# A change to a kernel

A Trainium2 kernel in raw Bass. Each change is traced through the code before it is run; then its result is given, and at the end why.

## The inputs

From the reference program:

~~~python
kernel_name = 'mk_seq_preln_d1_jaxref_r8_59a183'
~~~

The reference program's inputs, by name, type and shape:

~~~text
L0_attn_x: float32 [8, 512, 128]
L0_attn_qkv_w: float32 [128, 16, 192]
L0_attn_qkv_b: float32 [16, 192]
L0_attn_out_w: float32 [16, 64, 128]
L0_attn_out_b: float32 [128]
L0_ffn_Wqkv: float32 [6, 128, 3072]
L0_ffn_q_scale: float32 [6, 64]
L0_ffn_k_scale: float32 [6, 64]
L0_ffn_Wo: float32 [6, 1024, 128]
L0_ffn_ln_g: float32 [6, 128]
L0_ffn_ln_b: float32 [6, 128]
L0_ffn_W1: float32 [6, 128, 682]
L0_ffn_b1: float32 [6, 682]
L0_ffn_W2: float32 [6, 341, 128]
L0_ffn_b2: float32 [6, 128]
~~~

## The kernel

This version passes the check below. Parts that the changes do not touch are left out, as marked.

~~~python
from contextlib import ExitStack
import numpy as np
import concourse.bass as bass
from concourse import mybir
ALU = mybir.AluOpType
ACT = mybir.ActivationFunctionType
AX_X = mybir.AxisListType.X
F32 = mybir.dt.float32
BF16 = mybir.dt.bfloat16
P = 128
BATCH, SEQ, E = 8, 512, 128
HEADS, D = 16, 64
INNER = HEADS * D
PAIRS = HEADS // 2
QTILES = SEQ // P
# ... lines 16 to 18 left out
HCH = -(-DIM_INNER // P)
# ... lines 20 to 22 left out
MASKED = -1e30
# ... lines 24 to 28 left out
GROUPS = HEADS // 4
STEPS = GROUPS * KTILES
QK_CHUNKS = 4
# ... lines 32 to 34 left out
A_STEPS = HEADS * QTILES
# ... lines 36 to 40 left out
V_AT = {6: (0, 2), 7: (0, 3), 8: (0, 4), 13: (1, 0), 16: (1, 1)}
# ... lines 42 to 46 left out
def rotary_constants():
# ... lines 48 to 54 left out
    scale = base_scale[None, :] ** power[:, None]
# ... lines 56 to 60 left out
def mask_constants():
    d = np.arange(P)[:, None] - np.arange(P)[None, :]
    causal = np.where(d >= 0, 0.0, MASKED).astype(np.float32)
    band = np.where((d >= 0) & (d <= WINDOW), 0.0, MASKED).astype(np.float32)
    return causal, np.tile(band, (1, 4))
N_CONST = 4 + 2 + 2 + 6 + 1 + 2 + 2 * HCH + 1
WL_DMAS = 16 * (2 + HCH)
def build(nc, T, out, depth=DEPTH):
    ITEMS = depth * BATCH
    with ExitStack() as ctx:
# ... lines 71 to 76 left out
        YB = SEQ + 1
        yT = sb("yT", [P, BATCH * YB])
        w_qkv = sb("w_qkv", [P, 2, 3 * INNER])
        w_out = sb("w_out", [P, PAIRS, E])
        w1 = sb("w1", [P, 2 * DIM_INNER])
        w2 = sb("w2", [P, HCH, E])
        qT = sb("qT", [P, PAIRS, SEQ])
        kT = sb("kT", [P, PAIRS, SEQ])
# ... lines 85 to 91 stand in the diff
        sq = sb("sq", [P, 2, 512])
        prob = sb("prob", [P, 4, 512])
        probT = sb("probT", [P, 4, 4, P])
        hidden = sb("hidden", [P, HCH, SEQ])
        start = attnT[:].rearrange("p c q -> p (c q)")
        base_c = start[:, 0:512].rearrange("p (r t d) -> p r t d", r=2, t=QTILES)
        base_s = start[:, 512:1024].rearrange("p (r t d) -> p r t d", r=2, t=QTILES)
        scale_d = start[:, 1024:1024 + 2 * DEPTH * D].rearrange("p (r c) -> p r c", r=2)
        scale_sw = start[:, 2048:2048 + 2 * DEPTH * D].rearrange("p (r c) -> p r c", r=2)
        tab_c = sb("tab_c", [P, DEPTH, 2, QTILES, D])
        tab_s = sb("tab_s", [P, DEPTH, 2, QTILES, D])
        identf = sb("identf", [P, P])
        identb = sb("identb", [P, P], BF16)
        causal = sb("causal", [P, P], BF16)
        band = sb("band", [P, 4 * P], BF16)
        mean_w = sb("mean_w", [P, P])
        eps_c = sb("eps_c", [P, 1])
        lift_c = sb("lift_c", [P, 1])
        bq = sb("bq", [P, PAIRS])
        bk = sb("bk", [P, PAIRS])
        bv = sb("bv", [P, PAIRS])
        b_out = sb("b_out", [P, 1])
        ln_gb = sb("ln_gb", [P, 2, DEPTH])
        b1 = sb("b1", [P, 2, HCH, DEPTH])
        b2 = sb("b2", [P, DEPTH])
# ... lines 117 to 122 stand in the diff
        nm = sb("nm", [P, 4 * STEPS])
        rs = sb("rs", [P, 4 * STEPS])
        ri = sb("ri", [P, 4 * STEPS])
        x_tok = probT[:, 0]
        pj = [psum(f"pj{i}") for i in range(2)]
        pt = psum("pt")
        px = psum("px")
        ps = [psum(f"ps{i}") for i in range(2)]
# ... lines 131 to 137 stand in the diff
            gate_mm gate_out a_mm gelu prod w2_mm y2 tabs
            aq_mm aq_out ak_mm ak_out av_mm av_out a_scored a_maxed a_exped a_recip a_norm a_turned
            a_pt_even a_pt_odd a_pv a_o_out a_wo y0 fin_add fin_turned fin_out stored""".split()
        S = {k: sem(k) for k in names}
        block = ctx.enter_context(nc.Block())
        def first(n):
            return isinstance(n, int) and n == 0
        def second(n):
# ... lines 146 to 151 stand in the diff
                sp.dma_start(x_tok[:], T["x"][0].rearrange("(t p) e -> p t e", p=P)).then_inc(S["x_in"], 16)
                c = S["const_in"]
                sp.dma_start(identf[:], T["ident"]).then_inc(c, 16)
                sp.dma_start(mask_f, T["masks"]).then_inc(c, 16)
                for j in range(3):
                    sp.dma_start(w_qkv[:, 0, j * INNER:(j + 1) * INNER].rearrange("e (h d) -> e h d", d=D),
                                 T["a_qkv_w"][:, :, j * D:(j + 1) * D]).then_inc(S["wa_in"], 16)
                sp.dma_start(w_out[:], T["a_out_w"].rearrange("(c two) d e -> (two d) c e", two=2)).then_inc(S["wa_in"], 16)
                qkv_b = T["a_qkv_b"].rearrange("(c two) (j d) -> j two d c", two=2, j=3)
                for j, dst in enumerate((bq, bk, bv)):
                    for two in range(2):
                        sp.dma_start(dst[two * D:(two + 1) * D, :], qkv_b[j, two]).then_inc(c, 16)
                sp.dma_start(b_out[:], T["a_out_b"].unsqueeze(1)).then_inc(c, 16)
# ... lines 165 to 167 left out
                for r, name in enumerate(("q_scale", "k_scale")):
                    flat = T[name].rearrange("l d -> (l d)").unsqueeze(0).to_broadcast([P, DEPTH * D])
# ... lines 170 to 174 left out
                        lo = ag * DIM_INNER + i * P
                        sp.dma_start(b1[0:HROWS[i], ag, i], T["b1"][:, lo:lo + HROWS[i]].rearrange("l e -> e l")).then_inc(c, 16)
                sp.dma_start(b2[:], T["b2"].rearrange("l e -> e l")).then_inc(c, 16)
                sp.dma_start(w_qkv[:, 1], T["Wqkv"][0]).then_inc(S["wq_in"], 16)
# ... lines 179 to 187 stand in the diff
                    sp.dma_start(w1[:], T["W1"][bass.ds(l, 1)].rearrange("o e c -> e (o c)")).then_inc(S["wl_in"], 16)
                    for i in range(HCH):
                        sp.dma_start(w2[0:HROWS[i], i], T["W2"][bass.ds(l, 1), i * P:i * P + HROWS[i]].rearrange("o p e -> p (o e)")).then_inc(S["wl_in"], 16)
                sp.wait_ge(S["a_wo"], BATCH)
                load_rest(0)
                if depth > 1:
                    sp.wait_ge(S["qk_mm"], 1)
                    sp.dma_start(w_qkv[:, 0], T["Wqkv"][1]).then_inc(S["wq_in"], 16)
                if depth > 2:
                    with sp.Fori(1, depth - 1) as l:
                        sp.wait_ge(S["qk_mm"], l * (BATCH * QK_PER_ITEM) + 1)
                        sp.dma_start(w_qkv[:, bass.ds(l % 2, 1)], T["Wqkv"][bass.ds(l + 1, 1)].rearrange("o e c -> e o c")).then_inc(S["wq_in"], 16)
                        sp.wait_ge(S["w2_mm"], l * BATCH)
                        load_rest(l)
# ... lines 202 to 208 stand in the diff
                    sp.wait_ge(S["fin_add"], b)
                    sp.dma_start(xs[:], T["x1"][bass.ds(b, 1)].rearrange("o e s -> e (o s)")).then_inc(S["x1_in"], 16)
                    sp.wait_ge(S["fin_out"], b)
                    sp.dma_start(out[bass.ds(b - 1, 1)].rearrange("o (t p) e -> p (o t) e", p=P), x_tok[:]).then_inc(S["stored"], 16)
                sp.wait_ge(S["fin_out"], BATCH)
                sp.dma_start(out[BATCH - 1].rearrange("(t p) e -> p t e", p=P), x_tok[:]).then_inc(S["stored"], 16)
# ... lines 215 to 302 stand in the diff
                    pe.wait_ge(S["wq_in"], 16 * (n // BATCH) + 16)
                if t == 0 and c < 2:
                    if not first(n):
                        pe.wait_ge(S["v_out"], n * V_PER_ITEM - 1 + c)
                elif t == 1:
                    pe.wait_ge(S["v_out"], n * V_PER_ITEM + 1 + c)
                else:
                    pe.wait_ge(S["rotated"], n * QK_PER_ITEM + t * QK_CHUNKS + c - 1)
                pe.matmul(pj[c % 2][:], xs[:, t * P:(t + 1) * P], w_qkv[:, bass.ds((n // BATCH + 1) % 2, 1), c * 512:(c + 1) * 512].rearrange("p o c -> p (o c)"),
                          start=True, stop=True).then_inc(S["qk_mm"], 1)
            def project_v(n, kt):
                for g in range(2):
                    if kt < 3:
                        before = {0: QK_CHUNKS, 1: QK_CHUNKS + 2, 2: 4 * QK_CHUNKS}[kt]
                        pe.wait_ge(S["rotated"], n * QK_PER_ITEM + before - 1 + g)
                    else:
                        pe.wait_ge(S["v_out"], n * V_PER_ITEM + 2 * kt - 1 + g)
                    lo = 2 * INNER + g * 512
                    pe.matmul(pj[g][:], xs[:, kt * KT_STEP:kt * KT_STEP + P], w_qkv[:, bass.ds((n // BATCH + 1) % 2, 1), lo:lo + 512].rearrange("p o c -> p (o c)"),
                              start=True, stop=True).then_inc(S["v_mm"], 1)
# ... lines 323 to 332 left out
            def score(n, i):
                kt, g = divmod(i, GROUPS)
                if g == 0 and kt < QTILES:
                    pe.wait_ge(S["tqk_out"], n * QK_PER_ITEM + (kt + 1) * QK_CHUNKS)
                if not (first(n) and i < 2):
                    pe.wait_ge(S["exped"], n * STEPS + i - 1)
                pe.matmul(ps[i % 2][:], identb[:], band[:], start=True, stop=False, skip_group_check=True)
                r0 = kt * KT_STEP
                for j in range(4):
                    c, r = PAIRS // 2 * (g // 2) + j, (g % 2) * D
                    m = pe.matmul(ps[i % 2][:, j * P:(j + 1) * P], qT[r:r + D, c, r0:r0 + P], kT[r:r + D, c, r0:r0 + P],
                                  start=False, stop=True, skip_group_check=True)
                m.then_inc(S["scored"], 1)
            def turn(n, i):
                pe.wait_ge(S["pnorm"], n * STEPS + i + 1)
                if not (first(n) and i == 0):
                    pe.wait_ge(S["pt_out"], n * STEPS + i)
                for j in range(4):
                    m = pe.transpose(pt[:, j * P:(j + 1) * P], prob[:, i % 4, j * P:(j + 1) * P], identf[:])
                m.then_inc(S["pturned"], 1)
            def weigh(n, i):
                late = 1 - i % 2
                n, k = at(n, i - late)
                kt, g = divmod(k, GROUPS)
                if not late:
                    pe.wait_ge(S["pt_out"], n * STEPS + k + 1)
                    if g == 1:
                        pe.wait_ge(S["v_out"], n * V_PER_ITEM + 2 * kt + 2)
                    if not (first(n) and k == 1):
                        pe.wait_ge(S["o_out"], n * O_PER_ITEM + k // 2)
                c0 = 0 if kt == 0 else WINDOW
                for j in range(2 * late, 2 * late + 2):
                    for r in range(2):
                        h = 2 * (PAIRS // 2 * (g // 2) + j) + r
                        m = pe.matmul(pa[r * D:(r + 1) * D, j * P + c0:(j + 1) * P],
                                      V[:, kt, h * D:(h + 1) * D], probT[:, (k - 1 + r) % 4, j, c0:P],
                                      start=True, stop=True, skip_group_check=True)
                if late:
                    m.then_inc(S["pv_done"], 1)
            def project_out(n, c):
                if c == 0:
                    pe.wait_ge(S["wl_in"], (n // BATCH + 1) * WL_DMAS)
# ... lines 375 to 381 left out
            def ffn_gate(n, i):
                if i == 0:
                    pe.wait_ge(S["ln_done"], n + BATCH + 1)
# ... lines 385 to 387 left out
                pe.matmul(pf[0:HROWS[i], :], w1[:, lo:lo + HROWS[i]], xn[:], start=True, stop=True).then_inc(S["gate_mm"], 1)
            def ffn_up(n, i):
# ... lines 390 to 393 left out
                pe.matmul(pf[0:HROWS[i], :], w1[:, i * P:i * P + HROWS[i]], xn[:], start=True, stop=True).then_inc(S["a_mm"], 1)
            def ffn_down(n, i):
                if i == 0:
                    pe.wait_ge(S["prod"], n * HCH + HCH)
                m = pe.matmul(pf[:], w2[0:HROWS[i], i], hidden[0:HROWS[i], i], start=(i == 0), stop=(i == HCH - 1))
                if i == HCH - 1:
                    m.then_inc(S["w2_mm"], 1)
            def ffn_share(n, i, half):
                k = 2 * i + half
# ... lines 403 to 408 stand in the diff
                if k in (21, 23, 25):
                    ffn_gate(n - 1, k // 2 - 10)
                if k in (27, 30, 32):
# ... lines 412 to 414 left out
            def item(n, before=True, after=True):
                def is_on(table, i):
                    return i in table and (after or not table[i][0])
                for i in range(STEPS):
# ... lines 419 to 426 left out
                    if is_on(V_AT, i) and both:
                        o, kt = V_AT[i]
# ... lines 429 to 438 left out
                    if is_on(V_AT, i) and not both:
                        o, kt = V_AT[i]
# ... lines 441 to 463 left out
            weigh(last, STEPS - 2)
            weigh(last, STEPS - 1)
            weigh(ITEMS, 0)
# ... lines 467 to 469 left out
            with pe.Fori(1, BATCH + 1) as b:
                pe.wait_ge(S["fin_add"], b)
                for t in range(QTILES):
                    m = pe.transpose(px[:, t * P:(t + 1) * P], xin[:, t * P:(t + 1) * P], identf[:])
# ... lines 474 to 489 stand in the diff
            dve.tensor_copy(causal[:], mask_f[:, 0:P])
            dve.tensor_scalar(bq[:], bq[:], 1.0 / 8.0, None, ALU.mult)
            for r in range(2):
                v = scale_d[:, r].rearrange("p (l s j) -> p l s j", s=2, j=D // 2)
                dve.tensor_copy(scale_sw[:, r].rearrange("p (l s j) -> p l s j", s=2, j=D // 2), v[:, :, ::-1, :])
            dve.tensor_copy(band[:], mask_f[:, P:5 * P]).then_inc(S["consts"], 1)
            dve.wait_ge(S["consts"], 1)
            for l in range(depth):
                for r in range(2):
                    sd = scale_d[:, r, l * D:(l + 1) * D].unsqueeze(1).to_broadcast([P, QTILES, D])
                    ss = scale_sw[:, r, l * D:(l + 1) * D].unsqueeze(1).to_broadcast([P, QTILES, D])
# ... lines 501 to 541 stand in the diff
                else:
                    dve.wait_ge(S["v_mm"], n * V_PER_ITEM)
                shifted((n % BATCH) * YB, xs, S["xs_ok"])
            def rotate(n, t, c):
# ... lines 546 to 549 left out
                dve.tensor_reduce(n2[:, t % 2, 8 * c:8 * c + 8], sq[:, c % 2].rearrange("p (h d) -> p h d", d=D),
                                  AX_X, ALU.add).then_inc(S["summed"], 1)
# ... lines 552 to 558 left out
                dve.tensor_tensor(rot_s[:, c % 2].rearrange("p (h s j) -> p h s j", s=2, j=D // 2),
                                  swapped, ts, ALU.mult).then_inc(S["rotated"], 1)
# ... lines 561 to 563 left out
            def normalise(n, t):
# ... lines 565 to 567 left out
                dve.tensor_tensor(v, v, rn[:, t % 2, 0:HEADS].unsqueeze(2).to_broadcast([P, HEADS, D]), ALU.mult).then_inc(S["q_normed"], 1)
            def row_max(n, i):
                dve.wait_ge(S["scored"], n * STEPS + i + 1)
                dve.tensor_reduce(nm[:, 4 * i:4 * i + 4], ps[i % 2][:].rearrange("p (h k) -> p h k", h=4),
                                  AX_X, ALU.max, negate=True).then_inc(S["maxed"], 1)
            def inverse_sum(n, i):
                dve.wait_ge(S["exped"], n * STEPS + i + 1)
                dve.reciprocal(ri[:, 4 * i:4 * i + 4], rs[:, 4 * i:4 * i + 4]).then_inc(S["recipd"], 1)
            def copy_turned(n, i):
                dve.wait_ge(S["pturned"], n * STEPS + i + 1)
                if not (first(n) and i < 4):
                    dve.wait_ge(S["pv_done"], n * (STEPS // 2) + i // 2 - 1)
                dve.tensor_copy(probT[:, i % 4], pt[:].rearrange("p (h q) -> p h q", h=4)).then_inc(S["pt_out"], 1)
            def y_of(n):
                return yT[:, bass.ds((n % BATCH) * YB + 1, SEQ)]
            def add_attention(n):
                dve.wait_ge(S["wo_half"], 2 * n + 2)
                dve.tensor_tensor(y_of(n), y_of(n), pf[:], ALU.add).then_inc(S["y1"], 1)
# ... lines 586 to 592 stand in the diff
                dve.wait_ge(S["ln_rstd"], n + 2 * BATCH + 1)
                dve.tensor_tensor(xn[:], xn[:], rstd[:], ALU.mult).then_inc(S["ln_scaled"], 1)
                dve.wait_ge(S["ln_scaled"], n + 1)
                dve.tensor_scalar(xn[:], xn[:], ln_gb[:, 0, bass.ds(l, 1)], ln_gb[:, 1, bass.ds(l, 1)], ALU.mult, ALU.add).then_inc(S["ln_done"], 1)
            def ffn_product(n, i):
# ... lines 598 to 600 left out
                dve.scalar_tensor_tensor(out=hidden[0:M, i], in0=pf[0:M, :], scalar=b1[0:M, 0, i, bass.ds(n // BATCH, 1)],
                                         in1=hidden[0:M, i], op0=ALU.add, op1=ALU.mult).then_inc(S["prod"], 1)
            def add_ffn(n):
                dve.wait_ge(S["w2_mm"], n + 1)
                dve.scalar_tensor_tensor(out=y_of(n), in0=pf[:], scalar=b2[:, bass.ds(n // BATCH, 1)], in1=y_of(n),
                                         op0=ALU.add, op1=ALU.add).then_inc(S["y2"], 1)
# ... lines 607 to 657 left out
            for b in range(BATCH):
                if b >= 1:
                    dve.wait_ge(S["fin_out"], b)
                dve.wait_ge(S["x1_in"], b * 16 + 16)
# ... lines 662 to 670 stand in the diff
                act.wait_ge(S["ln_log"], k + 1)
                act.activation(rstd[:], rstd[:], ACT.Exp, scale=-0.5).then_inc(S["ln_rstd"], 1)
# ... lines 673 to 714 stand in the diff
                if not (first(n) and t == 0 and c < 2):
                    act.wait_ge(S["summed"], u - 1)
                act.activation(sq[:, c % 2], pj[c % 2][:], ACT.Square).then_inc(S["squared"], 1)
            def inverse_norm(n, t):
                act.wait_ge(S["n2_ok"], n * QTILES + t + 1)
                act.activation(rn[:, t % 2], n2[:, t % 2], ACT.Ln, scale=NORM_LIFT).then_inc(S["rn_log"], 1)
                act.wait_ge(S["rn_log"], n * QTILES + t + 1)
                act.activation(rn[:, t % 2], rn[:, t % 2], ACT.Exp, scale=-0.5, bias=lift_c[:, 0:1]).then_inc(S["rn_ok"], 1)
            def copy_qk(n, t, j):
                act.wait_ge(S["tqk"], n * QK_PER_ITEM + t * QK_CHUNKS + j + 1)
                dst = (qT, kT)[j // 2]
                act.activation(dst[:, 4 * (j % 2):4 * (j % 2) + 4, t * P:(t + 1) * P],
                               px[:].rearrange("p (c q) -> p c q", c=4), ACT.Copy).then_inc(S["tqk_out"], 1)
            def copy_v(n, kt):
                for g in range(2):
                    act.wait_ge(S["v_mm"], n * V_PER_ITEM + 2 * kt + g + 1)
                    act.activation(V[:, kt, g * 512:(g + 1) * 512], pj[g][:], ACT.Copy).then_inc(S["v_out"], 1)
            def exponentials(n, i):
# ... lines 733 to 735 left out
                for j in range(4):
                    m = act.activation(prob[:, i % 4, j * P:(j + 1) * P], ps[i % 2][:, j * P:(j + 1) * P], ACT.Exp,
                                       bias=nm[:, 4 * i + j:4 * i + j + 1], accum_out=rs[:, 4 * i + j:4 * i + j + 1])
                m.then_inc(S["exped"], 1)
            def copy_out(n, i):
                act.wait_ge(S["pv_done"], n * (STEPS // 2) + i // 2 + 1)
                kt, half = i // GROUPS, (i % GROUPS) // 2
# ... lines 743 to 745 left out
                act.activation(attnT[:, 4 * half:4 * half + 4, kt * KT_STEP + c0:kt * KT_STEP + P],
                               pa[:].rearrange("p (c q) -> p c q", c=4)[:, :, c0:P], ACT.Copy).then_inc(S["o_out"], 1)
# ... lines 748 to 764 left out
            def item(n, before=True, after=True):
                def is_on(table, i):
                    return i in table and (after or not table[i][0])
                for i in range(STEPS):
# ... lines 769 to 776 left out
                    if is_on(V_AT, i) and both:
                        o, kt = V_AT[i]
# ... lines 779 to 789 left out
                    if is_on(V_AT, i) and not both:
                        o, kt = V_AT[i]
# ... lines 792 to 821 left out
        def _(pool):
            def add(n, t, c):
# ... lines 824 to 867 left out
def kernel(**inputs):
# ... lines 869 to 879 left out
    causal, band = mask_constants()
# ... lines 881 to 888 left out
~~~

## The check

Each version is built for the chip and then run in the instruction-level simulator with its race detector on. The run must end, and the outputs must be finite and agree with the reference within bounds. A version can fail by a data race, a semaphore race, a deadlock, NaN or inf, wrong values, a read of memory that it has not written, or a refusal by the build. The simulator fills memory that was never written with NaN and refuses most reads of bytes that still belong to an earlier tile. The race detector takes semaphore waits and drains, with what follows from them, as order. Queue order serves between TensorE's matmuls and transposes, except in the row-tile case below; on another engine it does not order a compute instruction's write after an earlier compute instruction's read, whatever the distance. It also counts as data races, when nothing orders them, two engines on one PSUM bank and 32-partition quadrant, reads included; two matmuls from different row tiles of one tiling mode into one bank and quadrant; and two Pool instructions in which different Q7 cores both read or both write the same 16 partitions, the cores being counted from each operand's start partition. A wait on an engine's compute instruction covers its earlier compute instructions. Most reads of SBUF or PSUM bytes last written under another tensor's name are refused, padding included.

## Change 1, to the kernel above

~~~diff
--- before.py
+++ after.py
@@ -85,7 +85,7 @@
         V = sb("V", [P, KTILES, INNER])
         attnT = sb("attnT", [P, PAIRS, SEQ])
         qkn = sb("qkn", [P, 2, 2 * INNER])
-        probT_a = qkn[:].rearrange("p a (k q) -> p a k q", q=SEQ)
+        probT_a = qkn[:].rearrange("p a (k q) -> p (a k) q", q=SEQ)
         rot_c = sb("rot_c", [P, 2, 512])
         rot_s = sb("rot_s", [P, 2, 512])
         mask_f = rot_c[:].rearrange("p a c -> p (a c)")[:, 0:5 * P]
@@ -117,6 +117,7 @@
         xs = sb("xs", [P, SEQ])
         xin = sb("xin", [P, SEQ])
         xn = sb("xn", [P, SEQ])
+        xc = hidden[:, 0]
         rstd = hidden[:, HCH - 1]
         n2 = sb("n2", [P, 2, 2 * HEADS])
         rn = sb("rn", [P, 2, 2 * HEADS])
@@ -131,7 +132,7 @@
         po = [psum(f"po{i}") for i in range(2)]
         pa, pf = po
         pturn = [pt, px]
-        names = """const_in consts wa_in wq_in wl_in x_in x_turned x1_stored x1_in zeroed
+        names = """const_in consts wa_in wq_in wl_in x_in x_turned x_copied x1_sum x_kept x1_stored x1_in zeroed
             ln_src ln_mean ln_centred ln_squared ln_var ln_log ln_rstd ln_scaled ln_done
             xs_ok qk_mm squared summed rotated added n2_ok rn_log rn_ok q_normed k_normed tqk tqk_out
             v_mm v_out scored maxed exped recipd pnorm pturned pt_out pv_done o_out wo_half y1
@@ -146,6 +147,14 @@
             return isinstance(n, int) and n == 1
         def at(n, i):
             return (n, i) if i >= 0 else (n - 1, i + STEPS)
+        def at_a(b, s):
+            return (b, s) if s >= 0 else (b - 1, s + A_STEPS)
+        def ln_first(b):
+            return 0 if first(b) else 2 * b - 1
+        def ln_second(b):
+            return 2 * BATCH - 1 if isinstance(b, int) and b == BATCH - 1 else 2 * b + 2
+        def pair_tile(s):
+            return s // (2 * QTILES), s % (2 * QTILES) // 2
         @block.sync
         def _(sp):
             with nc.allow_non_contiguous_dma(reason="small vectors, once"):
@@ -179,9 +188,9 @@
                 with sp.Fori(1, BATCH) as b:
                     sp.wait_ge(S["x_turned"], b)
                     sp.dma_start(x_tok[:], T["x"][bass.ds(b, 1)].rearrange("o (t p) e -> p (o t) e", p=P)).then_inc(S["x_in"], 16)
-                    sp.wait_ge(S["ln_src"], b * 2)
+                    sp.wait_ge(S["x1_sum"], b)
                     sp.dma_start(T["x1"][bass.ds(b - 1, 1)].rearrange("o e s -> e (o s)"), xin[:]).then_inc(S["x1_stored"], 16)
-                sp.wait_ge(S["ln_src"], BATCH * 2)
+                sp.wait_ge(S["x1_sum"], BATCH)
                 sp.dma_start(T["x1"][BATCH - 1], xin[:]).then_inc(S["x1_stored"], 16)
                 def load_rest(l):
                     sp.dma_start(w_out[:], T["Wo"][bass.ds(l, 1)].rearrange("o (c p) e -> p (o c) e", p=P)).then_inc(S["wl_in"], 16)
@@ -202,7 +211,7 @@
                 if depth > 1:
                     sp.wait_ge(S["w2_mm"], (depth - 1) * BATCH)
                     load_rest(depth - 1)
-                sp.wait_ge(S["x1_stored"], 16 * BATCH + 16)
+                sp.wait_ge(S["x1_stored"], 16 * BATCH)
                 sp.wait_ge(S["y2"], ITEMS)
                 sp.dma_start(xs[:], T["x1"][0]).then_inc(S["x1_in"], 16)
                 with sp.Fori(1, BATCH) as b:
@@ -215,88 +224,145 @@
                 sp.wait_ge(S["stored"], 16 * BATCH)
         @block.tensor
         def _(pe):
-            def mean(bank, k):
-                pe.wait_ge(S["ln_src"], k + 1)
-                pe.matmul(bank[:], mean_w[:], xin[:], start=True, stop=True).then_inc(S["ln_mean"], 1)
+            def mean(bank, k, src=xin):
+                pe.matmul(bank[:], mean_w[:], src[:], start=True, stop=True).then_inc(S["ln_mean"], 1)
             def variance(bank, k):
                 pe.wait_ge(S["ln_squared"], k + 1)
                 pe.matmul(bank[:], mean_w[:], rstd[:], start=True, stop=True).then_inc(S["ln_var"], 1)
             pe.wait_ge(S["consts"], 1)
             pe.wait_ge(S["wa_in"], 64)
             pe.wait_ge(S["zeroed"], 1)
-            with pe.Fori(0, BATCH) as b:
+            def turn_x(b):
                 pe.wait_ge(S["x_in"], b * 16 + 16)
+                if not first(b):
+                    pe.wait_ge(S["aq_out"], b * PAIRS)
                 for t in range(QTILES):
-                    m = pe.transpose(px[:, t * P:(t + 1) * P], x_tok[:, t], identf[:])
+                    m = pe.transpose(pj[0][:, t * P:(t + 1) * P], x_tok[:, t], identf[:])
                 m.then_inc(S["x_turned"], 1)
-                mean(pj[1], b * 2)
-                variance(pj[0], b * 2)
-                pe.wait_ge(S["ln_done"], b + 1)
-                def project_qk(c):
-                    if c == 1:
-                        pe.wait_ge(S["av_out"], b * (2 * QTILES) + 2 * QTILES)
-                    elif c >= 2:
-                        pe.wait_ge(S["aq_out"], b * PAIRS + c)
-                    pe.matmul(pj[0][:], w_qkv[:, 0, c * P:(c + 1) * P], xn[:], start=True, stop=True).then_inc(S["aq_mm"], 1)
-                    if c >= 2:
-                        pe.wait_ge(S["ak_out"], b * PAIRS + c)
-                    pe.matmul(pj[1][:], w_qkv[:, 0, INNER + c * P:INNER + (c + 1) * P], xn[:], start=True, stop=True).then_inc(S["ak_mm"], 1)
-                def project_v(t, g):
+            def x_mean(b):
+                if not first(b):
+                    pe.wait_ge(S["ak_out"], b * PAIRS)
+                pe.wait_ge(S["x_copied"], b + 1)
+                mean(pj[1], ln_first(b), xs)
+            def project_qk_a(b, c):
+                if c == 0:
+                    pe.wait_ge(S["ln_done"], b + 1)
+                elif c == 2 and not first(b):
+                    pe.wait_ge(S["ln_centred"], ln_second(b - 1) + 1)
+                elif c == 2:
+                    pe.wait_ge(S["av_out"], 2 * QTILES - 1)
+                else:
+                    pe.wait_ge(S["aq_out"], b * PAIRS + c)
+                pe.matmul(pj[0][:], w_qkv[:, 0, c * P:(c + 1) * P], xn[:], start=True, stop=True).then_inc(S["aq_mm"], 1)
+                if c == 2 and not first(b):
+                    pe.wait_ge(S["ln_log"], ln_second(b - 1) + 1)
+                elif c == 2:
+                    pe.wait_ge(S["av_out"], 2 * QTILES)
+                elif c > 0:
+                    pe.wait_ge(S["ak_out"], b * PAIRS + c)
+                pe.matmul(pj[1][:], w_qkv[:, 0, INNER + c * P:INNER + (c + 1) * P], xn[:], start=True, stop=True).then_inc(S["ak_mm"], 1)
+            def project_v_a(b, t):
+                for g in range(2):
                     if t == 0:
-                        pe.wait_ge(S["aq_out"] if g == 0 else S["ak_out"], b * PAIRS + 1)
+                        pe.wait_ge(S["aq_out"] if g == 0 else S["ak_out"], b * PAIRS + 2)
                     else:
                         pe.wait_ge(S["av_out"], b * (2 * QTILES) + 2 * t + g - 1)
                     lo = 2 * INNER + g * 512
                     pe.matmul(pj[g][:], xn[:, t * P:(t + 1) * P], w_qkv[:, 0, lo:lo + 512], start=True, stop=True).then_inc(S["av_mm"], 1)
-                def score(s):
-                    h, qt = divmod(s, QTILES)
-                    r = (h % 2) * D
-                    if qt == 0 and h % 2 == 0:
-                        pe.wait_ge(S["ak_out"], b * PAIRS + h // 2 + 1)
-                    if s >= 2:
-                        pe.wait_ge(S["a_exped"], b * A_STEPS + s - 1)
-                    n = (qt + 1) * P
-                    pe.matmul(ps[s % 2][:, n - P:n], identb[:], causal[:], start=True, stop=False, skip_group_check=True)
-                    pe.matmul(ps[s % 2][:, 0:n], qT[r:r + D, h // 2, qt * P:n], kT[r:r + D, h // 2, 0:n],
-                              start=False, stop=True, skip_group_check=True).then_inc(S["a_scored"], 1)
-                def turn(s):
-                    qt = s % QTILES
-                    pe.wait_ge(S["a_norm"], b * A_STEPS + s + 1)
-                    if s >= 2:
-                        pe.wait_ge(S["a_pt_odd"] if s % 2 else S["a_pt_even"], b * (A_STEPS // 2) + s // 2)
-                    for kt in range(qt + 1):
-                        m = pe.transpose(pturn[s % 2][:, kt * P:(kt + 1) * P], prob[:, s % 4, kt * P:(kt + 1) * P], identf[:])
-                    m.then_inc(S["a_turned"], 1)
-                def weigh(h):
-                    c, r = divmod(h, 2)
-                    pe.wait_ge(S["a_pt_even"], b * (A_STEPS // 2) + (h + 1) * (QTILES // 2))
-                    pe.wait_ge(S["a_pt_odd"], b * (A_STEPS // 2) + (h + 1) * (QTILES // 2))
-                    if r == 0 and c >= 2:
+            def score_a(b, s):
+                c, qt = pair_tile(s)
+                r = (s % 2) * D
+                if s % (2 * QTILES) == 0:
+                    pe.wait_ge(S["ak_out"], b * PAIRS + c + 1)
+                if not (first(b) and s < 2):
+                    pe.wait_ge(S["a_exped"], b * A_STEPS + s - 1)
+                n = (qt + 1) * P
+                pe.matmul(ps[s % 2][:, n - P:n], identb[:], causal[:], start=True, stop=False, skip_group_check=True)
+                pe.matmul(ps[s % 2][:, 0:n], qT[r:r + D, c, qt * P:n], kT[r:r + D, c, 0:n],
+                          start=False, stop=True, skip_group_check=True).then_inc(S["a_scored"], 1)
+            def turn_a(b, s):
+                qt = pair_tile(s)[1]
+                pe.wait_ge(S["a_norm"], b * A_STEPS + s + 1)
+                if not (first(b) and s < 2):
+                    pe.wait_ge(S["a_pt_odd"] if s % 2 else S["a_pt_even"], b * (A_STEPS // 2) + s // 2)
+                for kt in range(qt + 1):
+                    m = pe.transpose(pturn[s % 2][:, kt * P:(kt + 1) * P], prob[:, s % 4, kt * P:(kt + 1) * P], identf[:])
+                m.then_inc(S["a_turned"], 1)
+            def weigh_a(b, s):
+                c, qt = pair_tile(s)
+                pe.wait_ge(S["a_pt_even"], b * (A_STEPS // 2) + s // 2 + 1)
+                pe.wait_ge(S["a_pt_odd"], b * (A_STEPS // 2) + s // 2 + 1)
+                if c == 0:
+                    pe.wait_ge(S["av_out"], b * (2 * QTILES) + 2 * qt + 2)
+                if qt == 0:
+                    if not (first(b) and c < 2):
                         pe.wait_ge(S["a_o_out"], b * PAIRS + c - 1)
-                    for kt in range(QTILES):
-                        m = pe.matmul(po[c % 2][r * D:(r + 1) * D, kt * P:SEQ], V[:, kt, h * D:(h + 1) * D],
-                                      probT_a[:, h % 2, kt, kt * P:SEQ], start=(kt == 0), stop=(kt == QTILES - 1),
+                    if c == 1 and not first(b):
+                        pe.wait_ge(S["x1_sum"], b)
+                for kt in range(qt + 1):
+                    for r in range(2):
+                        h = 2 * c + r
+                        m = pe.matmul(po[c % 2][r * D:(r + 1) * D, qt * P:(qt + 1) * P], V[:, kt, h * D:(h + 1) * D],
+                                      probT_a[:, (s + r) % 8, kt * P:(kt + 1) * P], start=(kt == 0), stop=(kt == qt),
                                       skip_group_check=True)
-                    m.then_inc(S["a_pv"], 1)
-                project_qk(0)
-                for t in range(QTILES):
-                    for g in range(2):
-                        project_v(t, g)
-                for s in range(A_STEPS + 4):
-                    if s < A_STEPS:
-                        score(s)
-                    if 2 <= s < A_STEPS + 2:
-                        turn(s - 2)
-                    if s % (2 * QTILES) == 3 and s // (2 * QTILES) + 1 < PAIRS:
-                        project_qk(s // (2 * QTILES) + 1)
-                    if s >= 4 and (s - 4) % QTILES == QTILES - 1:
-                        weigh((s - 4) // QTILES)
-                pe.wait_ge(S["a_o_out"], b * PAIRS + PAIRS)
-                for c in range(PAIRS):
-                    m = pe.matmul(pj[0][:], w_out[:, c], attnT[:, c], start=(c == 0), stop=(c == PAIRS - 1))
-                m.then_inc(S["a_wo"], 1)
-                mean(pj[1], b * 2 + 1)
-                variance(pj[0], b * 2 + 1)
+                m.then_inc(S["a_pv"], 1)
+            def project_out_a(b, c):
+                if c == 0:
+                    pe.wait_ge(S["a_o_out"], b * PAIRS + PAIRS)
+                m = pe.matmul(po[1][:], w_out[:, c], attnT[:, c], start=(c == 0), stop=(c == PAIRS - 1))
+                if c == PAIRS - 1:
+                    m.then_inc(S["a_wo"], 1)
+            def sequence(b, before=True, after=True):
+                for s in range(A_STEPS):
+                    score_a(b, s)
+                    if s >= 2 or before:
+                        turn_a(*at_a(b, s - 2))
+                    if s % 2 == 1 and (s >= 5 or before):
+                        weigh_a(*at_a(b, s - 5))
+                    if 3 <= s < 3 + QTILES:
+                        project_v_a(b, s - 3)
+                    if s % 8 == 5 and 5 < s < 56:
+                        project_qk_a(b, s // 8 + 1)
+                    if before:
+                        if 5 <= s < 9:
+                            project_out_a(b - 1, 2 * (s - 5))
+                            project_out_a(b - 1, 2 * (s - 5) + 1)
+                        if s == 10:
+                            pe.wait_ge(S["av_out"], b * (2 * QTILES) + 2 * QTILES - 1)
+                            pe.wait_ge(S["x1_sum"], b)
+                            mean(pj[0], ln_second(b - 1))
+                        if s == 12:
+                            pe.wait_ge(S["av_out"], b * (2 * QTILES) + 2 * QTILES)
+                            variance(pj[1], ln_second(b - 1))
+                    if after:
+                        if s == 55:
+                            turn_x(b + 1)
+                        if s == 57:
+                            x_mean(b + 1)
+                        if s == 59:
+                            variance(pj[0], ln_first(b + 1))
+                        if s == 61:
+                            project_qk_a(b + 1, 0)
+                        if s == 62:
+                            project_qk_a(b + 1, 1)
+            turn_x(0)
+            x_mean(0)
+            variance(pj[0], ln_first(0))
+            project_qk_a(0, 0)
+            project_qk_a(0, 1)
+            sequence(0, before=False)
+            with pe.Fori(1, BATCH - 1) as b:
+                sequence(b)
+            sequence(BATCH - 1, after=False)
+            turn_a(BATCH - 1, A_STEPS - 2)
+            weigh_a(BATCH - 1, A_STEPS - 4)
+            turn_a(BATCH - 1, A_STEPS - 1)
+            weigh_a(BATCH - 1, A_STEPS - 2)
+            for c in range(PAIRS):
+                project_out_a(BATCH - 1, c)
+            pe.wait_ge(S["x1_sum"], BATCH)
+            mean(pj[0], ln_second(BATCH - 1))
+            variance(pj[1], ln_second(BATCH - 1))
             def project_qk(n, t, c):
                 if t == 0 and c == 0:
                     pe.wait_ge(S["xs_ok"], n + 1)
@@ -403,6 +469,7 @@
                 if 4 <= k < 4 + PAIRS:
                     project_out(n - 1, k - 4)
                 if k == 14:
+                    pe.wait_ge(S["ln_src"], n)
                     mean(pf, n - 1 + 2 * BATCH)
                 if k == 17:
                     variance(pf, n - 1 + 2 * BATCH)
@@ -474,16 +541,16 @@
                 m.then_inc(S["fin_turned"], 1)
         @block.vector
         def _(dve):
-            def centre(bank, k):
+            def centre(bank, k, src=xin, dst=xn):
                 dve.wait_ge(S["ln_mean"], k + 1)
-                dve.tensor_tensor(xn[:], xin[:], bank[:], ALU.subtract).then_inc(S["ln_centred"], 1)
+                dve.tensor_tensor(dst[:], src[:], bank[:], ALU.subtract).then_inc(S["ln_centred"], 1)
             def shifted(base, dst, done):
                 dve.tensor_scalar(dst[0:D, :], yT[0:D, bass.ds(base + 1, SEQ)], 1.0, None, ALU.mult)
                 dve.tensor_scalar(dst[D:P, :], yT[D:P, bass.ds(base, SEQ)], 1.0, None, ALU.mult).then_inc(done, 1)
             dve.memset(mean_w[:], 1.0 / E)
             dve.memset(eps_c[:], EPS)
             dve.memset(lift_c[:], 0.5 * float(np.log(NORM_LIFT)))
-            dve.memset(hidden[:], 0.0).then_inc(S["x1_stored"], 16)
+            dve.memset(hidden[:], 0.0)
             dve.memset(yT[:], 0.0).then_inc(S["zeroed"], 1)
             dve.wait_ge(S["const_in"], 16 * N_CONST)
             dve.tensor_copy(identb[:], identf[:])
@@ -501,41 +568,79 @@
                     dve.tensor_tensor(tab_c[:, l, r], base_c[:, r], sd, ALU.mult)
                     m = dve.tensor_tensor(tab_s[:, l, r], base_s[:, r], ss, ALU.mult)
             m.then_inc(S["tabs"], 1)
-            with dve.Fori(0, BATCH) as b:
+            def take_x(b):
                 dve.wait_ge(S["x_turned"], b + 1)
-                dve.wait_ge(S["x1_stored"], b * 16 + 16)
-                dve.tensor_copy(xin[:], px[:]).then_inc(S["ln_src"], 1)
-                dve.wait_ge(S["ln_src"], b * 2 + 1)
-                centre(pj[1], b * 2)
-                dve.wait_ge(S["ln_rstd"], b * 2 + 1)
+                dve.tensor_copy(xs[:], pj[0][:]).then_inc(S["x_copied"], 1)
+            def x_centre(b):
+                dve.wait_ge(S["x_copied"], b + 1)
+                centre(pj[1], ln_first(b), src=xs)
+            def x_scale(b):
+                dve.wait_ge(S["ln_rstd"], ln_first(b) + 1)
                 dve.tensor_tensor(xn[:], xn[:], rstd[:], ALU.mult).then_inc(S["ln_done"], 1)
-                for s in range(A_STEPS + 2):
-                    if s < A_STEPS:
-                        n = (s % QTILES + 1) * P
-                        dve.wait_ge(S["a_scored"], b * A_STEPS + s + 1)
-                        dve.tensor_reduce(nm[:, s:s + 1], ps[s % 2][:, 0:n], AX_X, ALU.max, negate=True).then_inc(S["a_maxed"], 1)
-                    if 1 <= s <= A_STEPS:
-                        k = s - 1
-                        n = (k % QTILES + 1) * P
-                        dve.wait_ge(S["a_exped"], b * A_STEPS + k + 1)
-                        dve.reciprocal(ri[:, k:k + 1], rs[:, k:k + 1]).then_inc(S["a_recip"], 1)
-                        dve.wait_ge(S["a_recip"], b * A_STEPS + k + 1)
-                        dve.tensor_scalar(prob[:, k % 4, 0:n], prob[:, k % 4, 0:n], ri[:, k:k + 1], None, ALU.mult).then_inc(S["a_norm"], 1)
-                    if s >= 2 and s % 2 == 0:
-                        k = s - 2
-                        h, qt = divmod(k, QTILES)
-                        n = (qt + 1) * P
-                        dve.wait_ge(S["a_turned"], b * A_STEPS + k + 1)
-                        if h >= 2 and qt == 0:
-                            dve.wait_ge(S["a_pv"], b * HEADS + h - 1)
-                        dve.tensor_copy(probT_a[:, h % 2, 0:qt + 1, qt * P:(qt + 1) * P],
-                                        pturn[k % 2][:, 0:n].rearrange("p (k q) -> p k q", q=P)).then_inc(S["a_pt_even"], 1)
+            def keep_x(b):
+                if not first(b):
+                    dve.wait_ge(S["x1_stored"], b * 16)
+                dve.tensor_scalar(xin[:], xs[:], 1.0, None, ALU.mult).then_inc(S["x_kept"], 1)
+            def row_max_a(b, s):
+                n = (pair_tile(s)[1] + 1) * P
+                dve.wait_ge(S["a_scored"], b * A_STEPS + s + 1)
+                dve.tensor_reduce(nm[:, s:s + 1], ps[s % 2][:, 0:n], AX_X, ALU.max, negate=True).then_inc(S["a_maxed"], 1)
+            def divide_a(b, s):
+                n = (pair_tile(s)[1] + 1) * P
+                dve.wait_ge(S["a_exped"], b * A_STEPS + s + 1)
+                dve.reciprocal(ri[:, s:s + 1], rs[:, s:s + 1]).then_inc(S["a_recip"], 1)
+                dve.wait_ge(S["a_recip"], b * A_STEPS + s + 1)
+                dve.tensor_scalar(prob[:, s % 4, 0:n], prob[:, s % 4, 0:n], ri[:, s:s + 1], None, ALU.mult).then_inc(S["a_norm"], 1)
+            def copy_turned_a(b, s):
+                n = (pair_tile(s)[1] + 1) * P
+                dve.wait_ge(S["a_turned"], b * A_STEPS + s + 1)
+                if not (first(b) and s < 8):
+                    dve.wait_ge(S["a_pv"], b * (A_STEPS // 2) + s // 2 - 3)
+                dve.tensor_scalar(probT_a[:, s % 8, 0:n], pturn[0][:, 0:n], 1.0, None, ALU.mult).then_inc(S["a_pt_even"], 1)
+            def add_x(b):
                 dve.wait_ge(S["a_wo"], b + 1)
-                dve.scalar_tensor_tensor(out=xin[:], in0=pj[0][:], scalar=b_out[:, 0:1], in1=xin[:], op0=ALU.add, op1=ALU.add).then_inc(S["ln_src"], 1)
-                dve.wait_ge(S["ln_src"], b * 2 + 2)
-                centre(pj[1], b * 2 + 1)
-                dve.wait_ge(S["ln_rstd"], b * 2 + 2)
-                dve.tensor_tensor(yT[:, bass.ds(b * YB + 1, SEQ)], xn[:], rstd[:], ALU.mult).then_inc(S["y0"], 1)
+                dve.wait_ge(S["x_kept"], b + 1)
+                dve.scalar_tensor_tensor(out=xin[:], in0=po[1][:], scalar=b_out[:, 0:1], in1=xin[:], op0=ALU.add, op1=ALU.add).then_inc(S["x1_sum"], 1)
+            def y_scale(b):
+                dve.wait_ge(S["ln_rstd"], ln_second(b) + 1)
+                dve.tensor_tensor(yT[:, bass.ds(b * YB + 1, SEQ)], xc, rstd, ALU.mult).then_inc(S["y0"], 1)
+            def sequence(b, before=True, after=True):
+                for s in range(A_STEPS):
+                    row_max_a(b, s)
+                    if s >= 1 or before:
+                        divide_a(*at_a(b, s - 1))
+                    if s % 2 == 0 and (s >= 2 or before):
+                        copy_turned_a(*at_a(b, s - 2))
+                    if before:
+                        if s == 9:
+                            add_x(b - 1)
+                        if s == 11:
+                            dve.wait_ge(S["x1_sum"], b)
+                            centre(pj[0], ln_second(b - 1), dst=xc)
+                        if s == 14:
+                            y_scale(b - 1)
+                    if s == 20:
+                        keep_x(b)
+                    if after:
+                        if s == 56:
+                            take_x(b + 1)
+                        if s == 58:
+                            x_centre(b + 1)
+                        if s == 61:
+                            x_scale(b + 1)
+            take_x(0)
+            x_centre(0)
+            x_scale(0)
+            sequence(0, before=False)
+            with dve.Fori(1, BATCH - 1) as b:
+                sequence(b)
+            sequence(BATCH - 1, after=False)
+            divide_a(BATCH - 1, A_STEPS - 1)
+            copy_turned_a(BATCH - 1, A_STEPS - 2)
+            add_x(BATCH - 1)
+            dve.wait_ge(S["x1_sum"], BATCH)
+            centre(pj[0], ln_second(BATCH - 1), dst=xc)
+            y_scale(BATCH - 1)
             def shift_for_qkv(n):
                 if first(n):
                     dve.wait_ge(S["y0"], BATCH)
@@ -586,7 +691,7 @@
                 dve.wait_ge(S["y1"], n + 1)
                 shifted((n % BATCH) * YB, xin, S["ln_src"])
             def ffn_centre(n):
-                dve.wait_ge(S["ln_src"], n + 2 * BATCH + 1)
+                dve.wait_ge(S["ln_src"], n + 1)
                 centre(pf, n + 2 * BATCH)
             def ffn_scale(n):
                 l = n // BATCH
@@ -662,9 +767,9 @@
                 dve.tensor_tensor(xin[:], xs[:], yT[:, b * YB + 1:(b + 1) * YB], ALU.add).then_inc(S["fin_add"], 1)
         @block.scalar
         def _(act):
-            def square_centred(k):
+            def square_centred(k, src=xn):
                 act.wait_ge(S["ln_centred"], k + 1)
-                act.activation(rstd[:], xn[:], ACT.Square).then_inc(S["ln_squared"], 1)
+                act.activation(rstd[:], src[:], ACT.Square).then_inc(S["ln_squared"], 1)
             def inverse_deviation(bank, k):
                 act.wait_ge(S["ln_var"], k + 1)
                 act.activation(rstd[:], bank[:], ACT.Ln, bias=eps_c[:, 0:1]).then_inc(S["ln_log"], 1)
@@ -673,42 +778,71 @@
             act.preload_act_table_set("natural_log_exp_and_others")
             act.wait_ge(S["zeroed"], 1)
             act.wait_ge(S["consts"], 1)
-            with act.Fori(0, BATCH) as b:
-                square_centred(b * 2)
-                inverse_deviation(pj[0], b * 2)
-                def copy_qk(c):
-                    act.wait_ge(S["aq_mm"], b * PAIRS + c + 1)
-                    act.activation(qT[:, c], pj[0][:], ACT.Identity, bias=bq[:, c:c + 1], scale=1.0 / 8.0).then_inc(S["aq_out"], 1)
-                    act.wait_ge(S["ak_mm"], b * PAIRS + c + 1)
-                    act.activation(kT[:, c], pj[1][:], ACT.Identity, bias=bk[:, c:c + 1]).then_inc(S["ak_out"], 1)
-                copy_qk(0)
-                for t in range(QTILES):
-                    for g in range(2):
-                        act.wait_ge(S["av_mm"], b * (2 * QTILES) + 2 * t + g + 1)
-                        act.activation(V[:, t, g * 512:(g + 1) * 512], pj[g][:], ACT.Copy).then_inc(S["av_out"], 1)
-                for s in range(A_STEPS + 5):
-                    if s < A_STEPS:
-                        n = (s % QTILES + 1) * P
-                        act.wait_ge(S["a_maxed"], b * A_STEPS + s + 1)
-                        if s >= 4:
-                            act.wait_ge(S["a_turned"], b * A_STEPS + s - 3)
-                        act.activation(prob[:, s % 4, 0:n], ps[s % 2][:, 0:n], ACT.Exp, bias=nm[:, s:s + 1],
-                                       accum_out=rs[:, s:s + 1]).then_inc(S["a_exped"], 1)
-                    if 2 <= s < A_STEPS + 2 and s % 2 == 1:
-                        k = s - 2
-                        h, qt = divmod(k, QTILES)
-                        n = (qt + 1) * P
-                        act.wait_ge(S["a_turned"], b * A_STEPS + k + 1)
-                        act.activation(probT_a[:, h % 2, 0:qt + 1, qt * P:(qt + 1) * P],
-                                       pturn[k % 2][:, 0:n].rearrange("p (k q) -> p k q", q=P), ACT.Copy).then_inc(S["a_pt_odd"], 1)
-                    if s % (2 * QTILES) == 3 and s // (2 * QTILES) + 1 < PAIRS:
-                        copy_qk(s // (2 * QTILES) + 1)
-                    if s >= 5 and (s - 5) % (2 * QTILES) == 2 * QTILES - 1:
-                        c = (s - 5) // (2 * QTILES)
-                        act.wait_ge(S["a_pv"], b * HEADS + 2 * c + 2)
-                        act.activation(attnT[:, c], po[c % 2][:], ACT.Identity, bias=bv[:, c:c + 1]).then_inc(S["a_o_out"], 1)
-                square_centred(b * 2 + 1)
-                inverse_deviation(pj[0], b * 2 + 1)
+            def copy_qk_a(b, c):
+                act.wait_ge(S["aq_mm"], b * PAIRS + c + 1)
+                act.activation(qT[:, c], pj[0][:], ACT.Identity, bias=bq[:, c:c + 1], scale=1.0 / 8.0).then_inc(S["aq_out"], 1)
+                act.wait_ge(S["ak_mm"], b * PAIRS + c + 1)
+                act.activation(kT[:, c], pj[1][:], ACT.Identity, bias=bk[:, c:c + 1]).then_inc(S["ak_out"], 1)
+            def copy_v_a(b, t):
+                for g in range(2):
+                    act.wait_ge(S["av_mm"], b * (2 * QTILES) + 2 * t + g + 1)
+                    act.activation(V[:, t, g * 512:(g + 1) * 512], pj[g][:], ACT.Copy).then_inc(S["av_out"], 1)
+            def exponentials_a(b, s):
+                n = (pair_tile(s)[1] + 1) * P
+                act.wait_ge(S["a_maxed"], b * A_STEPS + s + 1)
+                if not (first(b) and s < 4):
+                    act.wait_ge(S["a_turned"], b * A_STEPS + s - 3)
+                act.activation(prob[:, s % 4, 0:n], ps[s % 2][:, 0:n], ACT.Exp, bias=nm[:, s:s + 1],
+                               accum_out=rs[:, s:s + 1]).then_inc(S["a_exped"], 1)
+            def copy_turned_a(b, s):
+                n = (pair_tile(s)[1] + 1) * P
+                act.wait_ge(S["a_turned"], b * A_STEPS + s + 1)
+                if not (first(b) and s < 8):
+                    act.wait_ge(S["a_pv"], b * (A_STEPS // 2) + s // 2 - 3)
+                act.activation(probT_a[:, s % 8, 0:n], pturn[1][:, 0:n], ACT.Copy).then_inc(S["a_pt_odd"], 1)
+            def copy_out_a(b, c):
+                act.wait_ge(S["a_pv"], b * (A_STEPS // 2) + QTILES * (c + 1))
+                if c == 0 and not first(b):
+                    act.wait_ge(S["a_wo"], b)
+                act.activation(attnT[:, c], po[c % 2][:], ACT.Identity, bias=bv[:, c:c + 1]).then_inc(S["a_o_out"], 1)
+            def sequence(b, before=True, after=True):
+                for s in range(A_STEPS):
+                    exponentials_a(b, s)
+                    if s % 2 == 1 and (s >= 3 or before):
+                        copy_turned_a(*at_a(b, s - 2))
+                    if s % 8 == 4 and (s > 4 or before):
+                        m, k = at_a(b, s - 12)
+                        copy_out_a(m, k // 8)
+                    if 4 <= s < 4 + QTILES:
+                        copy_v_a(b, s - 4)
+                    if before:
+                        if s == 11:
+                            square_centred(ln_second(b - 1), src=xc)
+                        if s == 13:
+                            inverse_deviation(pj[1], ln_second(b - 1))
+                    if s % 8 == 5 and 5 < s < 56:
+                        copy_qk_a(b, s // 8 + 1)
+                    if after:
+                        if s == 58:
+                            square_centred(ln_first(b + 1))
+                        if s == 60:
+                            inverse_deviation(pj[0], ln_first(b + 1))
+                        if s == 62:
+                            copy_qk_a(b + 1, 0)
+                        if s == 63:
+                            copy_qk_a(b + 1, 1)
+            square_centred(ln_first(0))
+            inverse_deviation(pj[0], ln_first(0))
+            copy_qk_a(0, 0)
+            copy_qk_a(0, 1)
+            sequence(0, before=False)
+            with act.Fori(1, BATCH - 1) as b:
+                sequence(b)
+            sequence(BATCH - 1, after=False)
+            copy_turned_a(BATCH - 1, A_STEPS - 1)
+            copy_out_a(BATCH - 1, PAIRS - 1)
+            square_centred(ln_second(BATCH - 1), src=xc)
+            inverse_deviation(pj[1], ln_second(BATCH - 1))
             def square(n, t, c):
                 u = n * QK_PER_ITEM + t * QK_CHUNKS + c
                 act.wait_ge(S["qk_mm"], u + 1)
~~~

### Trace

1. Hunks in order.
- `probT_a` becomes [P, 8, 512] slots over `qkn`.
- `xc = hidden[:, 0]` is new; `rstd` stays `hidden[:, HCH - 1]`.
- Semaphores `x_copied`, `x1_sum`, `x_kept` are added.
- Helpers `at_a`, `ln_first`, `ln_second`, `pair_tile` are added.
- SP waits on `x1_sum` for x1 stores; the final `x1_stored` threshold becomes 16*BATCH.
- PE: phase A is pipelined across sequences, with banks pj, po, ps, pt, px.
- PE late part: `ln_src` wait `n` before `mean(pf, ...)`.
- DVE: memset no longer increments `x1_stored`; new take_x, keep_x, add_x, y_scale.
- ACT: matching pipelining.

2. LN numbering. `ln_first`: b=0 gives 0, b=1 gives 1, b=2 gives 3, b=7 gives 13. `ln_second`: 0 gives 2, 1 gives 4, 6 gives 14, 7 gives 15. In the Fori, `ln_second(b - 1)` has a register b-1, giving 2(b-1)+2 = 2b, and `ln_first(b+1)` = 2b+1. Execution order: first(0)=0; sequence 0 at 57: first(1)=1; sequence 1: second(0)=2, then first(2)=3; sequence 6: second(5)=12, first(7)=13; sequence 7: second(6)=14; tail: second(7)=15. In sequence 7, b-1 = 6 is an int not equal to 7, giving 14. The first total is 16 = 2*BATCH, which meets the late offset `n + 2 * BATCH`. In `sequence(0)`, `ln_first(1)`: `first(1)` false, 1. The numbering agrees.

3. `ln_src` now counts only late increments. Late item n: `shifted(..., S["ln_src"])` increments once, `ffn_centre` waits n+1, PE at k==14 waits `n` for item n-1. These agree. The other user is `ffn_share`; any other wait on `ln_src` stands in left-out lines.

4. PE/ACT/DVE startup. turn_x(0) writes pj[0]; take_x copies to xs; x_mean waits x_copied 1 and writes pj[1]; centre to xn; ACT squares to rstd; variance to pj[0] waits ln_squared 1, which follows centre and take_x. ACT Ln to rstd: the PE read of rstd is covered by ln_var. x_scale waits ln_rstd. project_qk_a(0,0) waits ln_done. pj[0] was read by Ln, covered by rstd. pj[1] read by centre, covered. project_qk_a(0,1) waits aq_out 1 and ak_out 1. `rstd` initial: hidden memset in zeroed; ACT waits it.

5. Sequence 0, PE. score s=0 waits ak_out 1 and s=2 waits a_exped 1. Steps 3..6: project_v_a(0,t); t=0 waits aq_out 2 and ak_out 2, done by copy_qk_a(0,1). ACT copy_v_a at 4..7. PE at s=4, project_v t=1 waits av_out 1,2, from ACT s=4, which needs exponentials 4, needing a_maxed 5 from scored 5: PE score_a(4) precedes project_v at 4. ACT exp 4 also waits a_turned 1, turn(0) at PE s=2. Progress holds. At PE s=6, project_v t=3 waits av_out 4, 5, 6? For g=0: 2*3-1 = 5; g=1: 6. These come from ACT copy t=2 at s=6, whose exponentials 6 need score 6, issued before. Good.

6. weigh_a. At PE s=5, weigh(0, s=0) waits a_pt_even 1 and a_pt_odd 1: DVE copy of 0 at s=2, ACT copy of 1 at s=3. For c=0, qt=0 it waits av_out 2: ACT s=4. At s=7, weigh(2), qt=1, waits av_out 4, ACT s=5. At s=11, weigh(6), qt=3, av_out 8, ACT s=7. a_pt_even waits: s//2+1. DVE at s=4 copies 2; fine. The copy waits a_pv: at s=8 `8//2-3` = 1, weigh 0 done. Slots 0,1 are read by weigh 0, correct. Weigh 2's slots 2,3: copy 10 waits 2. Correct; copy 9 (odd) waits 4-3=1, also correct.

7. project_qk. s=13,21,...,53 give c=2..7. c=2 in b=0 waits av_out 7 then 8: pj[0] last read by av copy 7 (t=3,g=0), pj[1] by copy 8. c=3 waits aq_out 3. score at s=16 waits ak_out 3: ACT copy_qk_a at s=13. All before. For b≥1, c=2 waits ln_centred second(b-1)+1 for pj[0], and ln_log for pj[1]. The variance at s=12 precedes. V reads: attnT's writer is ordered by a_wo.

8. po banks. po[c%2]; weigh c, qt=0 waits a_o_out b*8+c-1, i.e. copy_out c-2. Copy_out c at ACT s: s%8==4, s-12 gives k//8: s=12 gives c=0, s=60 gives c=6, next s=4 gives k=-8→56, c=7. Weigh of pair c qt=0 is at PE s=8c+5; for c=2, s=21 requires copy_out 0 at ACT s=12. Good. copy_out 0 waits a_pv 4: weigh(6) at PE s=11. ACT s=12 needs exp 12, fine. For c=7: a_pv 32 is weigh(62), at PE s=3 of the next; ACT s=4. For b≥1, c=0 waits a_o_out b*8-1: copy c=6 frees po[0]. c=1 waits a_o_out 8b and x1_sum b: po[1] read by add_x. project_out_a at PE s=5..8 to po[1] waits a_o_out 8b: copy_out 7 has read po[1]. Weigh c=1, at s=13, waits x1_sum b from DVE s=9, after a_wo at PE s=8. No cycle.

9. DVE s=9 row_max needs scored 10 at PE s=9, after s=8 work, fine. ACT s=11 square_centred src xc waits ln_centred from DVE s=11, whose mean at PE s=10 waits av_out 8b+7 (ACT s=7) and x1_sum. Good. The DVE centre is after divide(10), needing exp 10 at ACT. ACT 12 is not required. DVE at 14 y_scale waits ln_rstd: ACT s=13, ln_var from PE s=12, ln_squared from ACT s=11. DVE row 14 needs score 14 which needs exped 13 (ACT s=12's exp). Fine. PE s=13's project_qk c=2 waits ln_log from ACT s=13; ACT's exp 13 needs maxed 14, from DVE s=13, scored 14 by PE s=13 score, before. Then ACT s=13 copy_turned(11) precedes: a_turned 12, PE turn(11) at s=13, before project_qk and weigh. That copy waits a_pv 5-3=2, fine.

10. Is mean's pj[0] at s=10 safe? PE writes pj[0] after av copy g=0 of t=3 read it: av_out +7. pj[1] at s=12: +8. Late x: turn_x(b+1) at s=55 waits aq_out (b+1)*8, copy_qk c=7 at ACT s=53, read of pj[0] done. x_mean pj[1] waits ak_out (b+1)*8.

11. xn: x_centre(b+1) at DVE s=58 writes xn, read by PE project_qk c=7 at s=53 and project_v at s≤6. Wait ln_mean, incremented by PE mean after c=7: in-order coverage. xn read by ACT square, x_scale waits ln_rstd; good. rstd for first(b+1): ACT square writes rstd at 58; y_scale DVE read rstd at s=14. Needs order: ACT wait ln_centred from DVE s=58, covers earlier DVE. For ln_second square at s=11 writing rstd: x_scale read rstd at DVE s=61 earlier; ln_centred later covers. xc: centre at DVE s=11 writes xc; ACT's earlier square read is covered by ln_rstd wait in y_scale. PE's variance read of rstd: Ln waits ln_var.

12. xs: take_x(b+1) at DVE s=56 writes xs; readers: PE mean(b) of xs, DVE centre and keep_x at s=20. DVE write after DVE read on the same engine: keep_x increments `x_kept`; is it awaited before s=56? add_x(b) waits x_kept b+1 only later. But divide_a waits a_recip (own semaphore) after keep_x: a wait on an engine's compute instruction covers its earlier compute instructions, so closed. PE mean read: ln_mean wait.

13. xin: keep_x(b) at s=20 writes xin. Readers: SP store x1[b-1], waited x1_stored b*16; PE mean second(b-1): ln_mean waited at s=11; DVE centre read: covered. SP loop order: iteration b waits x_turned b, loads x[b], waits x1_sum b, stores b-1. x1_sum b is produced in sequence b, s=9; x[b] load precedes turn_x(b) at sequence b-1 s=55. x_tok load of x[b+1] after the store issue of b-1: needed at sequence b s=55. No cycle. Is x1_stored b*16 a semaphore race? The next increment is issued after x1_sum b+1, which follows keep_x(b). Closed.

14. x_tok is `probT[:, 0]`, unused in phase A. y_scale writes yT; shift waits y0 BATCH. add_x wait x_kept holds. `nm[:, s]` in iteration b is rewritten: row_max after ACT exp read of the previous sequence; a_exped waits by the earlier divides cover it. `rs` written by ACT, read by DVE reciprocal 64 steps earlier: ACT waits a_maxed, covering DVE's earlier ones. prob slot s%4: ACT waits a_turned s-3, i.e. turn(s-4); DVE's divide of s-4 finished by that.

15. pt/px: turn(s) waits a_pt for s-2: even count b*32+s//2. Good for odd: s=3 waits 1. qT/kT: copy_qk for b+1, c=0,1 at ACT s=62,63 overwrites qT[:,0..1], read by scores s≤15; aq_mm covers by PE order. V overwrite at ACT s=4 of the next sequence: weigh(62) of the previous is at PE s=3, and project_v t=0 is after it; av_mm covers. But the last V readers: weigh is at s=1 and s=3: at_a(b, 1-5)=60, 62. Project_v at s=3 follows weigh in code. Closed.

16. attnT: tables in the start area. `base_c`, `base_s`, `scale_d` sit in attnT; copy_out 0 in b=0 writes attnT at ACT s=12 without waiting for `tabs`. It waits a_pv, from PE, which follows a_pt_even from DVE after tabs' code; DVE order covers. `mask_f` in rot_c is unaffected. Same-engine RAW: y_scale and centre waits exist; x_scale after x_centre is through ln_rstd.

17. Score order at wraparound: `score_a(b,0)` waits a_exped 64b-1: ps[0] last read by exp 62. Row_max read of it precedes exp. ak_out b*8+1 is ACT s=62 copy. PE at s=61 project_qk(b+1,0) waits ln_done b+2 from DVE s=61; DVE s=61 needs ln_rstd from ACT s=60, variance PE s=59, square ACT s=58, centre DVE 58, mean PE 57, take DVE 56, turn_x PE 55. PE 62 project_qk c=1 waits aq_out of c=0 at ACT s=62, after exp 62, whose maxed needs DVE s=62, scored by PE s=62 first. ACT s=62 precedes no turn needed except a_turned 59. No cycle. c=1 then waits nothing else.

18. Final: PE tail: turn 62, weigh 60, turn 63, weigh 62. turn_a(62) waits a_norm 63: DVE s=63 divides 62. weigh 60 waits pt_odd for 61: ACT s=63 copies 61. turn 63 needs divide 63, in the DVE tail. weigh 62 needs DVE copy 62 and ACT copy 63. Matches. copy_out 7 follows. Copy_out 6 at s=60. The project_out loop waits a_o_out 64. mean pj[0]: last reader of pj[0] in b=7 is ACT copy_qk c=7, aq_out 64 not directly awaited, but a_o_out 64 is later ACT. Good.

19. PSUM groups: weigh_a interleaves r=0 and r=1, in one bank but partitions 0-63 and 64-127, hence different quadrants. Within a quadrant, tile qt's start clears only bits; earlier tiles are complete, so data survives. Column tiles differ, row tile is full K=128, so no row tile conflict. Score row tiles: s%2 alternates r, into ps[0] with r=0 and ps[1] with r=64, with the full-K causal matmul in the same bank: a K=128 matmul and K=64 matmul differ in mode, as in the late score. Previously r also alternated. Late phase: xs overwritten by shift after y0; `hidden[:,0]` xc use before ffn gate: y_scale is DVE, gate waits ln_done n+BATCH+1, after it. x1 store of xin before the late `shifted` to xin: SP issues store of x1[7] after x1_sum 8. In the hunk context before `dve.wait_ge(S["y1"], n + 1)` no x1_stored wait is printed. y1 needs project_out(n), which waits wl_in, loaded by `load_rest(0)` on SP, issued after the store but not awaiting it.

20. Does anything wait for the last x1_stored before late `shifted` writes xin? The old threshold had the same shape: last store without a wait, unless in the left-out lines 607 to 657. The diff would show an altered threshold: every printed `x1_stored` threshold dropped by 16 with the memset increment. An unseen DVE wait for 16*BATCH+16 would now never be met, yet an unseen wait would have had to be changed and shown. The old maximum was 144, now 128. The old code thus passed without such a wait or with one at ≤128. Old: DMA read of xin against the late write had the same relation; the new store is issued relatively earlier, after x1_sum rather than the same increment. It yields no printed fault.

21. Weighing: slots, banks and counts agree. The riskiest new access is take_x rewriting `xs` after `keep_x`, closed by the `a_recip` self-waits, with the po[1] sharing closed by `x1_sum`. The forecast is a pass, with residual doubt about the last x1 store.

Verdict before the run: it passes the check (chance of passing: 77 in 100).

### Result

The version passed the check.

## Why change 1 passed

A near version deadlocked:

~~~text
DeadlockException: Deadlock detected!
simulate(): machine quiescent with 15 timeline(s) still parked — deadlock:
  Core 0: PE waits for ACT, ACT waits for PE.
  The program has branches, so an instruction said to be still to come may never run.
  Core 0: PE is stuck at I-1252 (Matmult, kernel.py:263): ln_log (Sem118) is 2 and must be >= 3. ACT I-8117 (Activation, kernel.py:775) would add 1, but comes 1 instruction after I-8115, where ACT is stuck; 6 more instructions would add to it.
  Core 0: ACT is stuck at I-8115 (Activation, kernel.py:785): ak_mm (Sem158) is 10 and must be >= 11. PE I-1252 (Matmult, kernel.py:263) would add 1, but PE is stuck at it; 13 
~~~

From that version to this one:

~~~diff
--- before.py
+++ after.py
@@ -816,6 +816,4 @@
                     if 4 <= s < 4 + QTILES:
                         copy_v_a(b, s - 4)
-                    if s % 8 == 5 and 5 < s < 56:
-                        copy_qk_a(b, s // 8 + 1)
                     if before:
                         if s == 11:
@@ -823,4 +821,6 @@
                         if s == 13:
                             inverse_deviation(pj[1], ln_second(b - 1))
+                    if s % 8 == 5 and 5 < s < 56:
+                        copy_qk_a(b, s // 8 + 1)
                     if after:
                         if s == 58:
~~~

The tightest place is step 13 of `sequence`. PE's `project_qk_a(b, 2)` issues the `aq_mm` matmul, then waits `S["ln_log"], ln_second(b - 1) + 1` before the `ak_mm` matmul overwrites `pj[1]`, which still holds the variance of the previous sequence. ACT produces that `ln_log` in `inverse_deviation(pj[1], ln_second(b - 1))`, also at s == 13. ACT's `copy_qk_a(b, 2)` waits for the same `ak_mm`. ACT must therefore run `inverse_deviation` first. This version does so: `if s == 13:` stands above `if s % 8 == 5 and 5 < s < 56:`.

The near version has them the other way round. With b = 1, PE needs `ln_log` >= 3 (`ln_second(0)` is 2) and sees 2, after the LNs numbered 0 and 1. ACT waits for `ak_mm` >= 1*8 + 2 + 1 = 11 and sees 10. The increment of `ln_log` comes one instruction after the one where ACT is stuck, and PE's matmul is the missing `ak_mm`. The rule is in the code: each engine runs its own stream in order, so a wait for the partner's later instruction, placed ahead of the increment that the partner is waiting for, closes a cycle. `inverse_deviation`'s own wait, `ln_var`, is met by PE's `variance` at s == 12, so the printed order leaves no cycle there.

On a chip. No chip run of this version is shown, and a pass in the simulator leaves that open.

The trace in hindsight. The forecast was right. Step 9 decided it: it took `ln_log` from ACT s=13 and checked the exponentials and `copy_turned_a` ahead of it, but did not compare `inverse_deviation` with `copy_qk_a(b, 2)` in the same step, the order in which the near version differs. Step 21 put the main risk on `xs` instead. Step 17 is false in "c=1 then waits nothing else": `elif c > 0` makes the `ak_mm` matmul wait `ak_out` >= (b+1)*8 + 1 as well. ACT's `copy_qk_a(b + 1, 0)` at s=62 meets it, so the finding stands. Step 20 is false in "the new store is issued relatively earlier": the old `ln_src` threshold `BATCH * 2` and the new `x1_sum` threshold `BATCH` are both met by the last `scalar_tensor_tensor` into `xin`; nothing hung on it. Steps 3 and 20 leaned on left-out lines; the run found no fault in `xin` between the last x1 store and the late `shifted`.

To carry over. When software pipelining puts several cross-engine exchanges into one step, compare the order of calls inside that step on both engines: an increment that the partner needs must stand ahead of any wait for that partner's later instruction.
